# A change to a kernel

A Trainium2 kernel in raw Bass. Each change is traced through the code before it is run; then its result is given, and at the end why.

## The inputs

From the reference program:

~~~python
kernel_name = 'mk_gnn_resnorm_d2_gnn_r32_9b8321'
~~~

The reference program's inputs, by name, type and shape:

~~~text
x: float32 [3125, 128]
src: int32 [103125]
dst: int32 [103125]
edge_type_8: int32 [103125]
edge_weight: float32 [103125]
L0_gnn_conv_w: float32 [3, 128, 128]
L0_gnn_conv_b: float32 [3, 128]
L0_gnn_lin_w: float32 [128, 512]
L0_gnn_lin_b: float32 [128]
L1_gnn_bases: float32 [4, 128, 128]
L1_gnn_w_comp: float32 [8, 4]
~~~

## The kernel

This version passes the check below. Parts that the changes do not touch are left out, as marked.

~~~python
import concourse.bass as bass
from concourse import mybir
from contextlib import ExitStack
def build_program(nc, x, src, dst, etype, eweight, conv_w, conv_b, lin_w, lin_b, bases, w_comp, out):
    fp32, bf16 = mybir.dt.float32, mybir.dt.bfloat16
    i32, u32 = mybir.dt.int32, mybir.dt.uint32
    ALU = mybir.AluOpType
    ACT = mybir.ActivationFunctionType
    AX = mybir.AxisListType
    ds = bass.ds
    P = 128
    N, D = x.shape
    E = src.shape[0]
    LAYERS = conv_w.shape[0]
# ... lines 15 to 23 stand in the diff
    WUSE = WIN - 1
    UB = 5
    NBUK = UB * P
    SSTEP = 165
    NSMP = E // SSTEP // BLK
# ... lines 29 to 31 left out
    CH = 480
# ... lines 33 to 35 left out
    CW = [CH] * (NCH - 1) + [N - CH * (NCH - 1)]
    SW = [CH] * (NCH - 1) + [LASTG * GN]
    COFF = [CH * NBLK * c for c in range(NCH)]
    ADJ = COFF[-1] + NBLK * SW[-1]
    UBT = 4
# ... lines 41 to 51 stand in the diff
            return ctx.enter_context(nc.sbuf_tensor(name, shape, dt))
        def sem(name):
            return ctx.enter_context(nc.semaphore(name))
        arena = sb("arena", [P, ADJ], bf16)
        hT = sb("hT", [P, N], fp32)
        dinv_all = sb("dinv_all", [P, N], fp32)
# ... lines 58 to 71 left out
        flag = sb("flag", [P, 1], i32)
        epst = sb("epst", [P, 1], fp32)
        compB = sb("compB", [P, RELS * NB], fp32)
        adj = arena[:, ADJ // 2:ADJ].bitcast(mybir.dt.float8e5)
        adj_codes = arena[:, ADJ // 2:ADJ].bitcast(mybir.dt.uint8)
# ... lines 77 to 83 stand in the diff
        swin = carve(13056, UB * SSTEP, i32, 4).rearrange("p (b e) -> p b e", b=UB)
        swinf = carve(16384, UB * SSTEP, fp32, 4).rearrange("p (b e) -> p b e", b=UB)
        EW = UB * WIN
        dwin = carve(20480, EW, i32, 4).rearrange("p (b e) -> p b e", b=UB)
        ewin = carve(25600, EW, i32, 4).rearrange("p (b e) -> p b e", b=UB)
        dwf = carve(30720, EW, fp32, 4).rearrange("p (b e) -> p b e", b=UB)
# ... lines 90 to 99 stand in the diff
        inT = carve(117376, TILES, fp32, 4)
        wst = carve(121600, LAYERS * D, fp32, 4).rearrange("p (l d) -> p l d", l=LAYERS)
# ... lines 102 to 108 left out
        totals = carve(47872, 4, fp32, 4)
# ... lines 110 to 115 left out
        RB = CH * NBLK * 2
        h_old = [carve(RB * l, N, fp32, 4) for l in range(LAYERS)]
        basesS = carve(12544, NB * D, fp32, 4).rearrange("p (b d) -> p b d", b=NB)
        srcI = carve(14592, TILES, u32, 4)
        dl = carve(17920, TILES, fp32, 4)
        wE = carve(RB + 12544, TILES, fp32, 4)
        tyE = carve(RB + 15872, TILES, fp32, 4)
        linbB = carve(RB + 19200, D, fp32, 4)
# ... lines 124 to 132 stand in the diff
        iota_w = carve(4 * RB + 19456, WN, fp32, 4)
        iota_wf = carve(4 * RB + 19712, P, fp32, 4)
# ... lines 135 to 140 stand in the diff
        zeros = arena[:, (5 * RB + 20480) // 2:(5 * RB + 20480) // 2 + 512]
        H4 = 12544
        g_h = [carve(H4 * l, N, fp32, 4) for l in range(LAYERS)]
        g_hs = carve(H4 * 3, N, fp32, 4)
        g_iota = carve(H4 * 4, N, fp32, 4)
        g_hot = carve(H4 * 5, N, fp32, 4)
        G0 = H4 * 6
        g_dst, g_src, g_w, g_ty = [carve(G0 + 3328 * a, TILES, dt, 4) for a, dt in enumerate((fp32, u32, fp32, fp32))]
        g_relw = carve(G0 + 4 * 3328, TILES, fp32, 4)
        g_coef = carve(G0 + 5 * 3328, TILES * NB, fp32, 4).rearrange("p (t b) -> p t b", b=NB)
        g_xb = carve(G0 + 33280, NBLK * D, fp32, 4).rearrange("p (s d) -> p s d", s=NBLK)
        g_tab = carve(G0 + 46080, NBLK * D, fp32, 4).rearrange("p (s d) -> p s d", s=NBLK)
        g_rows = carve(G0 + 58880, D, fp32, 4)
        g_linb = carve(G0 + 59392, D, fp32, 4)
        g_bases = carve(G0 + 59904, NB * D, fp32, 4).rearrange("p (b d) -> p b d", b=NB)
# ... lines 156 to 158 left out
        g_idx1 = carve(G0 + 62336, 8, u32, 4)
        g_nop = carve(G0 + 62368, 8, fp32, 4)
# ... lines 161 to 167 stand in the diff
        ps = ctx.enter_context(nc.psum_tensor("ps", [P, 8, 512], fp32))
        s_dst = sem("dst_loaded")
        s_raw = [sem(f"edges_loaded{a}") for a in range(4)]
        s_x = sem("x_loaded")
        s_wl = sem("weights_loaded")
        s_iota = sem("iotas_made")
# ... lines 174 to 189 left out
        s_dl = sem("window_places_ready")
        s_edst = sem("edges_stored")
# ... lines 192 to 208 left out
        s_back = [sem(f"reloaded{r}") for r in range(6)]
        s_xb = sem("x_plus_bias")
        s_lin = sem("lin_ready")
        s_var = sem("variance_ready")
# ... lines 213 to 218 stand in the diff
        s_mu = sem("tile_done")
        s_zero = sem("zeros_made")
        s_fold = sem("chunk_folded")
        s_af = sem("chunk_sum_ready")
        s_fin = sem("chunk_transformed")
        s_fv = sem("chunk_variance")
        s_fs = sem("chunk_std")
        s_y = sem("chunk_normalised")
        s_out = sem("chunk_stored")
# ... lines 228 to 231 left out
        e_ld = sem("g_loaded")
        e_io = sem("g_constants_made")
        e_idx = sem("g_indices_ready")
        e_hot = sem("g_onehots_ready")
        e_ga = [sem(f"g_rows_gathered{p}") for p in range(LAYERS + NB)]
# ... lines 237 to 256 left out
        GG = TPB // 3
# ... lines 258 to 266 left out
        GC = UBT * BLK
        GW = [min(N, GC * (c + 1)) - GC * c for c in range(NUB)]
        PASSES = 1 + LAYERS + NB
        def general_sp(sp):
            sp.wait_ge(s_x1d, 16 * NUB)
# ... lines 272 to 278 stand in the diff
            for l in range(LAYERS):
                sp.wait_ge(e_tc, NUB * (l + 1))
                sp.dma_start(table_d.rearrange("(s p) d -> p s d", p=BLK), g_tab[0:BLK]).then_inc(e_td, 16)
            sp.wait_ge(e_x1, 1)
            sp.dma_start(x1_d.rearrange("(s p) d -> p s d", p=BLK), g_xb[0:BLK]).then_inc(e_x1d, 16)
# ... lines 284 to 286 left out
        def general_pool(pool):
            pool.wait_ge(s_x1d, 16 * NUB)
            nc.gpsimd.iota(g_iota[:, :], pattern=[[1, N]], base=0, channel_multiplier=0, allow_small_or_imprecise_dtypes=True).then_inc(e_io, 1)
            nc.gpsimd.memset(g_rows[:, :], 1.0).then_inc(e_io, 1)
            nc.gpsimd.memset(g_zero[:, :], 0.0).then_inc(e_io, 1)
            nc.gpsimd.memset(g_nop[:, :], 0.0).then_inc(e_nop, 1)
            for p in range(1, PASSES):
                table = table_d if p <= LAYERS else x1_d
# ... lines 295 to 297 left out
                    pool.wait_ge(e_x1d, 16)
                with pool.Fori(0, TILES) as t:
# ... lines 300 to 307 stand in the diff
                ins = nc.scalar.activation(dinv_all[:, GC * c:GC * c + GW[c]], ps[:, c, 0:GW[c]], ACT.Sqrt, bias=onesf[:, 0:1])
                ins.then_inc(e_sq, 1)
            for l in range(LAYERS):
                for c in range(NUB):
                    act.wait_ge(e_min, NUB * l + c + 1)
                    nc.scalar.activation(work[:, 1, 0:GW[c]], work[:, 1, 0:GW[c]], ACT.Exp).then_inc(e_exp, 1)
            for r in range(2):
                act.wait_ge(e_var, r + 1)
                nc.scalar.activation(g_std[0:BLK, 0:NBLK], g_mv[0:BLK, :, 1], ACT.Sqrt, bias=epst[0:BLK, 0:1]).then_inc(e_std, 1)
        def general_dve(dve, link):
            V = nc.vector
# ... lines 319 to 341 stand in the diff
            V.reciprocal(dinv_all[:, :], dinv_all[:, :]).then_inc(e_dinv, 1)
            dve.wait_ge(e_dinv, 1)
            for l in range(LAYERS):
                link(V.tensor_copy(g_h[l][:, :], hT[:, :]))
                V.tensor_tensor(g_hs[:, :], hT[:, :], dinv_all[:, :], ALU.mult).then_inc(e_hs, 1)
                for j in range(NUB):
# ... lines 348 to 351 left out
                    V.tensor_copy(g_tab[0:BLK, b0:b0 + nb, :], ps[0:BLK, 7, 0:nb * D].rearrange("p (s d) -> p s d", d=D)).then_inc(e_tc, 1)
# ... lines 353 to 365 left out
            def take(n, j, into):
                b0, nb = blocks_of(j)[0], len(blocks_of(j))
                dve.wait_ge(e_lin, NUB * n + j + 1)
                o = into[0:BLK, b0:b0 + nb, :]
                V.tensor_tensor(o, ps[0:BLK, 7, 0:nb * D].rearrange("p (s d) -> p s d", d=D), o, ALU.add).then_inc(e_lc, 1)
            def norm(r, v):
                for s in range(NBLK):
                    link(V.bn_stats(g_bn[0:BLK, 0:6], v[0:BLK, s, :]))
                    ins = V.bn_aggr(g_mv[0:BLK, s, :], g_bn[0:BLK, 0:6])
                    ins.then_inc(e_var, 1) if s == NBLK - 1 else link(ins)
                dve.wait_ge(e_std, r + 1)
                link(V.reciprocal(g_std[0:BLK, 0:NBLK], g_std[0:BLK, 0:NBLK]))
                for s in range(NBLK):
                    ins = V.tensor_scalar(v[0:BLK, s, :], v[0:BLK, s, :], g_mv[0:BLK, s, 0:1], g_std[0:BLK, s:s + 1], ALU.subtract, ALU.mult)
                    ins.then_inc((e_x1, e_y)[r], 1) if s == NBLK - 1 else link(ins)
# ... lines 381 to 394 left out
            dve.wait_ge(e_lc, NUB * (1 + NB))
            norm(1, g_tab)
        def general_pe(pe):
            T = nc.tensor
            pe.wait_ge(e_io, 3)
            pe.wait_ge(e_ld, 16 * 8)
            def tiles(p):
                with pe.Fori(0, TILES) as t:
                    if p > 0:
# ... lines 404 to 410 stand in the diff
                for c in range(NUB):
                    last = T.matmul(ps[:, c, 0:GW[c]], g_zero[:, :], g_iota[:, 0:GW[c]],
                                    start=True, stop=False, skip_group_check=True)
                last.then_inc(e_mm, 1)
            clear()
            tiles(0)
            for l in range(LAYERS):
                pe.wait_ge(e_hs, l + 1)
                for j in range(NUB):
# ... lines 420 to 423 left out
                    last.then_inc(e_tab, 1)
# ... lines 425 to 430 left out
            for j in range(NUB):
# ... lines 432 to 440 left out
                last.then_inc(e_lin, 1)
            for b in range(NB):
# ... lines 443 to 447 left out
                for j in range(NUB):
                    pe.wait_ge(e_lc, NUB * (1 + b) + j)
                    for q, s in enumerate(blocks_of(j)):
                        last = T.matmul(ps[0:BLK, 7, D * q:D * (q + 1)], g_hs[:, BLK * s:BLK * (s + 1)], g_bases[:, b, :], start=True, stop=True)
# ... lines 452 to 461 stand in the diff
                sp.dma_start(convb[:, :], conv_b.rearrange("l d -> d l")).then_inc(s_wl, 16)
            sp.dma_start(compB[:, :], w_comp.rearrange("(o r) b -> o (r b)", o=1).broadcast_to([P, RELS * NB])).then_inc(s_wl, 16)
            sp.dma_start(xst[0:BLK], x.rearrange("(s p) d -> p s d", p=BLK)).then_inc(s_x, 16)
            sp.wait_ge(s_dinv, 1)
# ... lines 466 to 472 stand in the diff
            sp.dma_start(dinv_all[:, :], dinv_d[0:N].rearrange("(o n) -> o n", o=1).broadcast_to([P, N])).then_inc(s_dinvl, 16)
# ... lines 474 to 478 left out
            A0 = NCH * (LAYERS - 1)
# ... lines 480 to 491 stand in the diff
            sp.dma_start(xb[0:BLK], x.rearrange("(s p) d -> p s d", p=BLK)).then_inc(s_back[4], 16)
            for j in range(NUB):
# ... lines 494 to 516 stand in the diff
            nc.gpsimd.memset(dwin[:, :, WUSE:WIN], 0).then_inc(s_const, 1)
            nc.gpsimd.memset(ewin[:, :, WUSE:WIN], 0).then_inc(s_const, 1)
            edges_of = [a.rearrange("(n o) -> n o", o=1) for a in (dst, src)]
            pool.wait_ge(s_idxs, 1)
            for b in range(UB):
                nc.gpsimd.indirect_dma_start(out=swin[:, b, :], out_offset=None, in_=edges_of[0],
                                             in_offset=bass.IndirectOffsetOnAxis(ap=idx_s[:, b:b + 1], axis=0)).then_inc(s_swin, 16)
            pool.wait_ge(s_idxw, 1)
            for b in range(UB):
                for a, win in enumerate((dwin, ewin)):
                    nc.gpsimd.indirect_dma_start(out=win[:, b, 0:WUSE], out_offset=None, in_=edges_of[a],
                                                 in_offset=bass.IndirectOffsetOnAxis(ap=idx_w[:, b:b + 1], axis=0)).then_inc(s_bwin, 16)
            for t in range(NUB + 1):
                if t < NUB:
# ... lines 531 to 533 left out
                    nc.gpsimd.tensor_tensor(wk, wk, u[0:BLK, b0:b0 + nb, 0, :], ALU.subtract).then_inc(s_r1, 1)
                if t >= 1:
# ... lines 536 to 538 left out
                    nc.gpsimd.tensor_tensor(u[0:BLK, b0:b0 + nb, 2, :], wk, u[0:BLK, b0:b0 + nb, 1, :], ALU.subtract).then_inc(s_u, 1)
            pool.wait_ge(s_agg, NCH * (LAYERS - 1) + 5)
            nc.gpsimd.iota(iota_w[:, :], pattern=[[1, WN]], base=0, channel_multiplier=0, allow_small_or_imprecise_dtypes=True).then_inc(s_zero, 1)
            nc.gpsimd.memset(carry[:, :], 0.0).then_inc(s_zero, 1)
            pool.wait_ge(s_agg, NCH * (LAYERS - 1) + 6)
            nc.gpsimd.memset(zeros[:, :], 0.0).then_inc(s_zero, 1)
# ... lines 545 to 552 stand in the diff
                        pool.wait_ge(s_x1d, 16 * NUB)
# ... lines 554 to 571 stand in the diff
            def take(dest, rows, cols):
                nonlocal n
                act.wait_ge(s_job, n + 1)
                nc.scalar.copy(dest, ps[0:rows, n % 7, 0:cols]).then_inc(s_ev, 1)
                n += 1
# ... lines 577 to 584 stand in the diff
            act.wait_ge(s_deg, 1)
            nc.scalar.activation(deg[:, :, :], deg[:, :, :], ACT.Sqrt, bias=onesf[:, 0:1]).then_inc(s_sq, 1)
# ... lines 587 to 641 left out
            for j in range(NUB):
                b0, nb = blocks_of(j)[0], len(blocks_of(j))
                act.wait_ge(s_var, j + 1)
                nc.scalar.activation(rstd[0:BLK, b0:b0 + nb], mv[0:BLK, b0:b0 + nb, 1], ACT.Sqrt, bias=epst[0:BLK, 0:1]).then_inc(s_std, 1)
# ... lines 646 to 654 stand in the diff
        def _(dve):
            chain = [0]
            def link(ins):
                chain[0] = chain[0] + 1
                ins.then_inc(s_vch, 1)
                dve.wait_ge(s_vch, chain[0])
            def rolled(lo, hi, links, body):
                start = chain[0]
                with dve.Fori(lo, hi) as i:
                    chain[0] = (i - lo) * links + start
                    body(i)
                chain[0] = start + links * (hi - lo)
            V = nc.vector
            dve.wait_ge(s_iota, 5)
# ... lines 669 to 680 left out
            link(V.tensor_scalar(baseT[:, :], baseT[:, :], MAGIC, float(WBACK), ALU.subtract, ALU.subtract))
            dve.wait_ge(s_swin, 16 * UB)
            link(V.tensor_copy(swinf[:, :, :], swin[:, :, :]))
            for b in range(UB):
                link(V.tensor_scalar(junk[:, 0:SSTEP], swinf[:, b, :], thr_g[:, b:b + 1], None, ALU.is_lt, ALU.add, accum_out=pos[:, 1, b:b + 1]))
            link(V.tensor_tensor(pos[:, 2, :], pos[:, 0, :], pos[:, 1, :], ALU.add))
# ... lines 687 to 697 stand in the diff
            link(V.tensor_copy(dwf[:, :, :], dwin[:, :, :]))
            link(V.tensor_scalar(hif[:, :, :], swf[:, :, :], 0.5, 1.0 / BLK, ALU.add, ALU.mult))
            link(V.tensor_scalar(hif[:, :, :], hif[:, :, :], -0.5, MAGIC, ALU.add, ALU.add))
            link(V.tensor_scalar(hif[:, :, :], hif[:, :, :], MAGIC, None, ALU.subtract))
            V.scalar_tensor_tensor(swf[:, :, :], hif[:, :, :], float(-BLK), swf[:, :, :], ALU.mult, ALU.add).then_inc(s_win, 1)
# ... lines 703 to 705 left out
            V.scalar_tensor_tensor(hif[:, :, :], dwf[:, :, :], float(NBLK), hif[:, :, :], ALU.mult, ALU.add).then_inc(s_win, 1)
# ... lines 707 to 710 left out
            V.tensor_reduce(totals[:, 0:1], deg[:, :, :], AX.XY, ALU.add).then_inc(s_tot, 1)
# ... lines 712 to 794 left out
            L = LAYERS - 1
# ... lines 796 to 808 stand in the diff
                    dve.wait_ge(s_back[4], 16)
                    link(V.tensor_tensor(xb[0:BLK], xb[0:BLK], linbB[0:BLK, None, :].broadcast_to([BLK, NBLK, D]), ALU.add))
                post(L, c)
                if c == 1:
                    dve.wait_ge(s_back[1], 64)
# ... lines 814 to 818 left out
            V.tensor_scalar(totals[:, 2:3], most[:, 7:8], float(CODE8), float(E) / P, ALU.is_lt, ALU.mult).then_inc(s_tot, 1)
# ... lines 820 to 824 left out
            for t in range(NUB + 1):
# ... lines 826 to 836 left out
                if t > 0:
# ... lines 838 to 840 left out
                    for q in range(b0, b0 + nb):
                        ins = V.tensor_scalar(xb[0:BLK, q, :], xb[0:BLK, q, :], mv[0:BLK, q, 0:1], rstd[0:BLK, q:q + 1], ALU.subtract, ALU.mult)
                        ins.then_inc(s_x1, 1) if q == b0 + nb - 1 else link(ins)
            dve.wait_ge(s_x1, NUB)
            dve.wait_ge(s_back[0], 64)
            before = chain[0]
# ... lines 847 to 907 stand in the diff
        @block.tensor
        def _(pe):
            T = nc.tensor
            pe.wait_ge(s_const, 5)
            pe.wait_ge(s_cmp, NSMP)
            for b in range(UB):
                for k in range(NSMP):
                    last = T.matmul(ps[:, 7, b:b + 1], cmp[0:BLK, k, P * b:P * (b + 1)], ones[0:BLK, 0:1], start=(k == 0), stop=(k == NSMP - 1))
            last.then_inc(s_cnt, 1)
            n = 0
            def job(parts):
# ... lines 919 to 921 left out
                for o0, o1, src_ap, rows in parts:
                    last = T.transpose(ps[0:src_ap.shape[1], n % 7, o0:o1], src_ap, ident[0:rows, 0:rows])
                last.then_inc(s_job, 1)
# ... lines 925 to 928 left out
            for a in range(4):
# ... lines 930 to 936 stand in the diff
            pe.wait_ge(s_x, 16)
            for c in range(NCH):
                job([(BLK * q, BLK * (q + 1), xst[0:BLK, 4 * c + q, :], BLK) for q in range(min(4, NBLK - 4 * c))])
            for a, v in enumerate((swf, hif)):
# ... lines 941 to 1033 left out
            for r in range(3):
                pe.wait_ge(s_back[r], (64, 64, 16)[r])
            for j in range(NUB):
# ... lines 1037 to 1039 left out
                for q, s in enumerate(blocks_of(j)):
                    for k in range(LAYERS + 1):
                        hk = h_old[k] if k < LAYERS else hT
                        last = T.matmul(ps[0:BLK, 5 + j % 3, D * q:D * (q + 1)], hk[:, BLK * s:BLK * (s + 1)], linT[:, k, :],
                                        start=(k == 0), stop=(k == LAYERS))
                last.then_inc(s_lin, 1)
            pe.wait_ge(s_flag, 1)
            covered = pe.value_load(flag[0:1, 0:1], min_val=0, max_val=1)
            with pe.If(covered == 1):
# ... lines 1049 to 1084 stand in the diff
        'L0_gnn_lin_b', 'L1_gnn_bases', 'L1_gnn_w_comp']
_OUTS = [((3125, 128), 'float32')]
# ... lines 1087 to 1104 left out
~~~

## The check

Each version is built for the chip and then run in the instruction-level simulator with its race detector on. The run must end, and the outputs must be finite and agree with the reference within bounds. A version can fail by a data race, a semaphore race, a deadlock, NaN or inf, wrong values, a read of memory that it has not written, or a refusal by the build. The simulator fills memory that was never written with NaN and refuses most reads of bytes that still belong to an earlier tile. The race detector takes semaphore waits and drains, with what follows from them, as order. Queue order serves between TensorE's matmuls and transposes, except in the row-tile case below; on another engine it does not order a compute instruction's write after an earlier compute instruction's read, whatever the distance. It also counts as data races, when nothing orders them, two engines on one PSUM bank and 32-partition quadrant, reads included; two matmuls from different row tiles of one tiling mode into one bank and quadrant; and two Pool instructions in which different Q7 cores both read or both write the same 16 partitions, the cores being counted from each operand's start partition. A wait on an engine's compute instruction covers its earlier compute instructions. Most reads of SBUF or PSUM bytes last written under another tensor's name are refused, padding included.

## Change 1, to the kernel above

~~~diff
--- before.py
+++ after.py
@@ -15,9 +15,14 @@
     RELS, NB = w_comp.shape
     BLK = 125
     NBLK = N // BLK
-    TILES = E // BLK
-    TPB = TILES // NBLK
-    assert N == NBLK * BLK and E == TILES * BLK and TILES == TPB * NBLK
+    ROWL = E // BLK
+    TILES = -(-E // P)
+    TPB = 33
+    NCHK = -(-TILES // TPB)
+    LTILES = TILES - TPB * (NCHK - 1)
+    LNODES = N - P * (NCHK - 1)
+    PADN = 4095
+    assert N == NBLK * BLK and E == ROWL * BLK and 0 < LNODES <= P
     BW = 5
     QW = BW * NBLK
     WIN = 256
@@ -41,11 +46,12 @@
     NUB = -(-NBLK // UBT)
     WN = 48
     WBACK = 21
-    LO = [BLK * j // TPB - WBACK for j in range(TPB)]
+    LO = [P * j // TPB - WBACK for j in range(TPB)]
     MAGIC = 12582912.0
     EPS = 1e-5
     BIG = 6 * P
     TAILR = TILES - BIG
+    LEFT = E - (TILES - 1) * P
     ctx = ExitStack()
     with ctx:
         def sb(name, shape, dt):
@@ -77,7 +83,7 @@
         CODE8 = 0x48
         def carve(byte, cols, dt, size):
             return arena[:, byte // 2:(byte + cols * size) // 2].bitcast(dt)
-        dstP = carve(0, TILES, i32, 4)
+        dstP = carve(0, ROWL, i32, 4)
         thr = carve(3300 + 28, NBUK, fp32, 4)
         cmp = arena[:, 3200:3200 + UB * NBUK].rearrange("p (k g) -> p k g", k=UB)
         samp = carve(12800, 32, fp32, 4)
@@ -90,10 +96,10 @@
         swf = carve(35840, EW, fp32, 4).rearrange("p (b e) -> p b e", b=UB)
         hif = carve(40960, EW, fp32, 4).rearrange("p (b e) -> p b e", b=UB)
         junk = carve(46080, 1024, fp32, 4)
-        RAW = 7 * BLK
-        raws = [carve(72000 + 3520 * a, RAW, dt, 4).rearrange("p (b e) -> p b e", b=7)
+        RAW = 7 * P
+        raws = [carve(72000 + 3584 * a, RAW, dt, 4).rearrange("p (b e) -> p b e", b=7)
                 for a, dt in enumerate((i32, i32, i32, fp32))]
-        rawf = [carve(86400 + 3520 * a, RAW, fp32, 4).rearrange("p (b e) -> p b e", b=7) for a in range(3)] + [raws[3]]
+        rawf = [carve(86400 + 3584 * a, RAW, fp32, 4).rearrange("p (b e) -> p b e", b=7) for a in range(3)] + [raws[3]]
         edgeT = [carve(97280 + 3328 * a, TILES, dt, 4) for a, dt in enumerate((fp32, u32, fp32, fp32))]
         baseT = carve(110720, TILES, fp32, 4)
         dlT = carve(114048, TILES, fp32, 4)
@@ -124,9 +130,9 @@
         coef = carve(3 * RB, TILES * NB, fp32, 4).rearrange("p (t b) -> p t b", b=NB)
         relw = carve(3 * RB + 13312, TILES, fp32, 4)
         xb = carve(4 * RB, NBLK * D, fp32, 4).rearrange("p (s d) -> p s d", s=NBLK)
-        acc = carve(4 * RB + 12800, NB * BLK, fp32, 4)
-        carry = carve(4 * RB + 14848, NB * BLK, fp32, 4)
-        aggf = carve(4 * RB + 16896, NB * BLK, fp32, 4).rearrange("p (b n) -> p b n", b=NB)
+        acc = carve(4 * RB + 12800, NB * P, fp32, 4)
+        carry = carve(4 * RB + 14848, NB * P, fp32, 4)
+        aggf = carve(4 * RB + 16896, NB * P, fp32, 4).rearrange("p (b n) -> p b n", b=NB)
         bnst = carve(4 * RB + 18944, UBT * 8, fp32, 4).rearrange("p (t s) -> p t s", t=UBT)
         mv = carve(4 * RB + 19072, NBLK * 2, fp32, 4).rearrange("p (t s) -> p t s", s=2)
         rstd = carve(4 * RB + 19328, NBLK, fp32, 4)
@@ -135,6 +141,7 @@
         ystage = carve(4 * RB + 20480, 2 * D, fp32, 4).rearrange("p (s d) -> p s d", s=2)
         fst = carve(4 * RB + 21504, 16, fp32, 4)
         idxg = carve(4 * RB + 21632, TPB, u32, 4)
+        x1r = carve(2 * RB, NCHK * D, fp32, 4).rearrange("p (s d) -> p s d", s=NCHK)
         gat = carve(5 * RB, TPB * D, fp32, 4).rearrange("p (j d) -> p j d", j=TPB)
         MS = 3
         mov = carve(5 * RB + 17408, MS * NB * WN, fp32, 4).rearrange("p (s b w) -> p s b w", s=MS, b=NB)
@@ -161,7 +168,7 @@
         g_zero = carve(G0 + 62400, P, fp32, 4)
         table_d = nc.dram_tensor("table_scratch", [N, D], fp32, kind="Internal").ap()
         dinv_d = nc.dram_tensor("dinv_scratch", [NBUK * BW], fp32, kind="Internal").ap()
-        edge_d = [nc.dram_tensor(f"edge_scratch{a}", [BLK, TILES], dt, kind="Internal").ap()
+        edge_d = [nc.dram_tensor(f"edge_scratch{a}", [P, TILES], dt, kind="Internal").ap()
                   for a, dt in enumerate((fp32, u32, fp32, fp32, fp32))]
         h_d = [nc.dram_tensor(f"h_scratch{l}", [P, N], fp32, kind="Internal").ap() for l in range(LAYERS)]
         x1_d = nc.dram_tensor("x1_scratch", [N, D], fp32, kind="Internal").ap()
@@ -213,6 +220,8 @@
         s_std = sem("std_ready")
         s_x1 = sem("x1_ready")
         s_x1d = sem("x1_stored")
+        s_x1r = sem("x1_rows_loaded")
+        s_pad = sem("edge_tail_padded")
         s_idx = sem("indices_ready")
         s_g = [sem(f"gathered{g}") for g in range(3)]
         s_m = sem("moving_ready")
@@ -272,7 +281,7 @@
             sp.wait_ge(s_zero, 3)
             sp.dma_start(hT[:, :], h_d[0]).then_inc(e_ld, 16)
             for t, a in ((g_dst, 4), (g_src, 1), (g_w, 3), (g_ty, 2)):
-                sp.dma_start(t[0:BLK], edge_d[a]).then_inc(e_ld, 16)
+                sp.dma_start(t[:, :], edge_d[a]).then_inc(e_ld, 16)
             sp.dma_start(g_bases[:, :, :], bases.rearrange("b i o -> i b o")).then_inc(e_ld, 16)
             sp.dma_start(g_linb[:, :], lin_b.rearrange("(o d) -> o d", o=1).broadcast_to([P, D])).then_inc(e_ld, 16)
             sp.dma_start(g_xb[0:BLK], x.rearrange("(s p) d -> p s d", p=BLK)).then_inc(e_ld, 16)
@@ -300,8 +309,8 @@
                     pool.wait_ge(e_idx, t + (TILES * (p - 1) + 1))
                     pool.wait_ge(e_nop, t + (TILES * (p - 1) + 1))
                     nc.gpsimd.tensor_tensor(g_nop[:, 0:1], epst[:, 0:1], epst[:, 0:1], ALU.add).then_inc(e_nop, 1)
-                    nc.gpsimd.indirect_dma_start(out=g_rows[0:BLK, :], out_offset=None, in_=table,
-                                                 in_offset=bass.IndirectOffsetOnAxis(ap=g_idx1[0:BLK, 0:1], axis=0)).then_inc(e_ga[p - 1], 16)
+                    nc.gpsimd.indirect_dma_start(out=g_rows[:, :], out_offset=None, in_=table,
+                                                 in_offset=bass.IndirectOffsetOnAxis(ap=g_idx1[:, 0:1], axis=0)).then_inc(e_ga[p - 1], 16)
         def general_act(act):
             act.wait_ge(e_mm, TILES + 1)
             for c in range(NUB):
@@ -319,23 +328,23 @@
             dve.wait_ge(e_ld, 16 * 8)
             dve.wait_ge(e_io, 3)
             for r in range(RELS):
-                link(V.scalar_tensor_tensor(g_relw[0:BLK, :], g_ty[0:BLK, :], float(r), g_w[0:BLK, :], ALU.is_equal, ALU.mult))
+                link(V.scalar_tensor_tensor(g_relw[:, :], g_ty[:, :], float(r), g_w[:, :], ALU.is_equal, ALU.mult))
                 for b in range(NB):
-                    k = compB[0:BLK, r * NB + b:r * NB + b + 1]
+                    k = compB[:, r * NB + b:r * NB + b + 1]
                     if r == 0:
-                        link(V.tensor_scalar(g_coef[0:BLK, :, b], g_relw[0:BLK, :], k, None, ALU.mult))
+                        link(V.tensor_scalar(g_coef[:, :, b], g_relw[:, :], k, None, ALU.mult))
                     else:
-                        link(V.scalar_tensor_tensor(g_coef[0:BLK, :, b], g_relw[0:BLK, :], k, g_coef[0:BLK, :, b], ALU.mult, ALU.add))
+                        link(V.scalar_tensor_tensor(g_coef[:, :, b], g_relw[:, :], k, g_coef[:, :, b], ALU.mult, ALU.add))
             def onehots(p):
                 with dve.Fori(0, TILES) as t:
                     dve.wait_ge(e_mm, t + ((TILES + 1) * p + 1))
                     if p > 0:
-                        V.tensor_copy(g_idx1[0:BLK, 0:1], g_src[0:BLK, ds(t, 1)]).then_inc(e_idx, 1)
+                        V.tensor_copy(g_idx1[:, 0:1], g_src[:, ds(t, 1)]).then_inc(e_idx, 1)
                     if p <= LAYERS:
-                        V.tensor_scalar(g_hot[0:BLK, :], g_iota[0:BLK, :], g_dst[0:BLK, ds(t, 1)], None, ALU.is_equal).then_inc(e_hot, 1)
+                        V.tensor_scalar(g_hot[:, :], g_iota[:, :], g_dst[:, ds(t, 1)], None, ALU.is_equal).then_inc(e_hot, 1)
                     else:
-                        co = g_coef[0:BLK, ds(t, 1), p - 1 - LAYERS]
-                        V.tensor_scalar(g_hot[0:BLK, :], g_iota[0:BLK, :], g_dst[0:BLK, ds(t, 1)], co, ALU.is_equal, ALU.mult).then_inc(e_hot, 1)
+                        co = g_coef[:, ds(t, 1), p - 1 - LAYERS]
+                        V.tensor_scalar(g_hot[:, :], g_iota[:, :], g_dst[:, ds(t, 1)], co, ALU.is_equal, ALU.mult).then_inc(e_hot, 1)
                 dve.wait_ge(e_mm, (TILES + 1) * (p + 1))
             onehots(0)
             dve.wait_ge(e_sq, NUB)
@@ -404,7 +413,7 @@
                         pe.wait_ge(e_ga[p - 1], t * 16 + 16)
                     pe.wait_ge(e_hot, t + (TILES * p + 1))
                     for c in range(NUB):
-                        last = T.matmul(ps[:, c, 0:GW[c]], g_rows[0:BLK, :], g_hot[0:BLK, GC * c:GC * c + GW[c]],
+                        last = T.matmul(ps[:, c, 0:GW[c]], g_rows[:, :], g_hot[:, GC * c:GC * c + GW[c]],
                                         start=False, stop=False, skip_group_check=True)
                     last.then_inc(e_mm, 1)
             def clear():
@@ -452,10 +461,13 @@
                     last.then_inc(e_lin, 1)
         @block.sync
         def _(sp):
-            sp.dma_start(dstP[0:BLK, :], dst.rearrange("(p t) -> p t", t=TILES)).then_inc(s_dst, 16)
+            sp.dma_start(dstP[0:BLK, :], dst.rearrange("(p t) -> p t", t=ROWL)).then_inc(s_dst, 16)
             for a, arr in enumerate((dst, src, etype, eweight)):
-                sp.dma_start(raws[a][:, 0:6, :], arr[0:BIG * BLK].rearrange("(b p e) -> p b e", p=P, e=BLK)).then_inc(s_raw[a], 16)
-                sp.dma_start(raws[a][0:TAILR, 6, :], arr[BIG * BLK:E].rearrange("(p e) -> p e", e=BLK)).then_inc(s_raw[a], 16)
+                sp.dma_start(raws[a][:, 0:6, :], arr[0:BIG * P].rearrange("(b p e) -> p b e", p=P, e=P)).then_inc(s_raw[a], 16)
+            sp.wait_ge(s_pad, 4)
+            for a, arr in enumerate((dst, src, etype, eweight)):
+                sp.dma_start(raws[a][0:TAILR - 1, 6, :], arr[BIG * P:E - LEFT].rearrange("(p e) -> p e", e=P)).then_inc(s_raw[a], 16)
+                sp.dma_start(raws[a][TAILR - 1:TAILR, 6, 0:LEFT], arr[E - LEFT:E].rearrange("(p e) -> p e", e=LEFT)).then_inc(s_raw[a], 16)
             sp.dma_start(wst, conv_w.rearrange("l o i -> o l i")).then_inc(s_wl, 16)
             sp.dma_start(lst, lin_w).then_inc(s_wl, 16)
             with nc.allow_non_contiguous_dma(reason="three short columns"):
@@ -466,7 +478,7 @@
             sp.dma_start(dinv_d.rearrange("(b p k) -> p b k", p=P, k=BW), deg[:, :, :]).then_inc(s_dinvd, 16)
             sp.wait_ge(s_dl, 1)
             for a, t in enumerate((dlT, edgeT[1], edgeT[2], edgeT[3], edgeT[0])):
-                sp.dma_start(edge_d[a], t[0:BLK, :]).then_inc(s_edst, 16)
+                sp.dma_start(edge_d[a], t[:, :]).then_inc(s_edst, 16)
             sp.wait_ge(s_dinvd, 16)
             with nc.allow_non_contiguous_dma(reason="a column per row block"):
                 sp.dma_start(dinv_col[0:BLK, :], dinv_d[0:N].rearrange("(s p) -> p s", p=BLK)).then_inc(s_dinvl, 16)
@@ -480,12 +492,12 @@
             sp.wait_ge(s_edst, 80)
             sp.wait_ge(s_hs, 16 * LAYERS)
             sp.dma_start(h_old[0], h_d[0]).then_inc(s_back[0], 16)
-            sp.dma_start(srcI[0:BLK], edge_d[1]).then_inc(s_back[0], 16)
-            sp.dma_start(dl[0:BLK], edge_d[0]).then_inc(s_back[0], 16)
+            sp.dma_start(srcI[:, :], edge_d[1]).then_inc(s_back[0], 16)
+            sp.dma_start(dl[:, :], edge_d[0]).then_inc(s_back[0], 16)
             sp.dma_start(basesS[:, :, :], bases.rearrange("b i o -> i b o")).then_inc(s_back[0], 16)
             sp.dma_start(h_old[1], h_d[1]).then_inc(s_back[1], 16)
-            sp.dma_start(wE[0:BLK], edge_d[3]).then_inc(s_back[1], 16)
-            sp.dma_start(tyE[0:BLK], edge_d[2]).then_inc(s_back[1], 16)
+            sp.dma_start(wE[:, :], edge_d[3]).then_inc(s_back[1], 16)
+            sp.dma_start(tyE[:, :], edge_d[2]).then_inc(s_back[1], 16)
             sp.dma_start(linbB[:, :], lin_b.rearrange("(o d) -> o d", o=1).broadcast_to([P, D])).then_inc(s_back[1], 16)
             sp.dma_start(h_old[2], h_d[2]).then_inc(s_back[2], 16)
             sp.wait_ge(s_agg, A0 + 3)
@@ -494,23 +506,31 @@
                 b0, b1 = blocks_of(j)[0], blocks_of(j)[-1] + 1
                 sp.wait_ge(s_x1, j + 1)
                 sp.dma_start(x1_d[b0 * BLK:b1 * BLK, :].rearrange("(s p) d -> p s d", p=BLK), xb[0:BLK, b0:b1, :]).then_inc(s_x1d, 16)
-            out_v = out.rearrange("(s p) d -> s p d", p=BLK)
+            FULL = P * (NCHK - 1)
+            out_v = out[0:FULL, :].rearrange("(s p) d -> s p d", p=P)
             sp.wait_ge(s_flag, 1)
             covered = sp.value_load(flag[0:1, 0:1], min_val=0, max_val=1)
             with sp.If(covered == 1):
-                with sp.Fori(0, NBLK) as c:
+                sp.wait_ge(s_x1d, 16 * NUB)
+                sp.dma_start(x1r[:, 0:NCHK - 1, :], x1_d[0:FULL, :].rearrange("(s p) d -> p s d", p=P)).then_inc(s_x1r, 16)
+                sp.dma_start(x1r[0:LNODES, NCHK - 1, :], x1_d[FULL:N, :]).then_inc(s_x1r, 16)
+                with sp.Fori(0, NCHK - 1) as c:
                     sp.wait_ge(s_y, c + 1)
-                    sp.dma_start(out_v[ds(c, 1), :, :].rearrange("s p d -> (s p) d"), ystage[0:BLK, 0, :]).then_inc(s_out, 16)
-                sp.wait_ge(s_out, 16 * NBLK)
+                    sp.dma_start(out_v[ds(c, 1), :, :].rearrange("s p d -> (s p) d"), ystage[:, 0, :]).then_inc(s_out, 16)
+                sp.wait_ge(s_y, NCHK)
+                sp.dma_start(out[FULL:N, :], ystage[0:LNODES, 0, :]).then_inc(s_out, 16)
+                sp.wait_ge(s_out, 16 * NCHK)
             with sp.Else():
                 general_sp(sp)
         @block.gpsimd
         def _(pool):
+            for a in range(4):
+                nc.gpsimd.memset(raws[a][:, 6, :], PADN if a == 0 else 0).then_inc(s_pad, 1)
             nc.gpsimd.iota(thr[:, :], pattern=[[BW, NBUK]], base=0, channel_multiplier=0, allow_small_or_imprecise_dtypes=True).then_inc(s_iota, 1)
             nc.gpsimd.iota(thr_g[:, :], pattern=[[BW * P, UB]], base=0, channel_multiplier=BW, allow_small_or_imprecise_dtypes=True).then_inc(s_iota, 1)
             nc.gpsimd.iota(iota_f[:, :], pattern=[[1, P]], base=0, channel_multiplier=-1, allow_small_or_imprecise_dtypes=True).then_inc(s_iota, 1)
             nc.gpsimd.iota(iota_v[:, :, :], pattern=[[1, P], [0, 8]], base=0, channel_multiplier=0, allow_small_or_imprecise_dtypes=True).then_inc(s_iota, 1)
-            nc.gpsimd.iota(baseT[:, :], pattern=[[BLK, TILES]], base=0, channel_multiplier=0, allow_small_or_imprecise_dtypes=True).then_inc(s_iota, 1)
+            nc.gpsimd.iota(baseT[:, :], pattern=[[P, TILES]], base=0, channel_multiplier=0, allow_small_or_imprecise_dtypes=True).then_inc(s_iota, 1)
             nc.gpsimd.memset(ones[:, :], 1.0).then_inc(s_const, 1)
             nc.gpsimd.memset(onesf[:, :], 1.0).then_inc(s_const, 1)
             nc.gpsimd.memset(epst[:, :], EPS).then_inc(s_const, 1)
@@ -545,8 +565,8 @@
             pool.wait_ge(s_flag, 1)
             covered = pool.value_load(flag[0:1, 0:1], min_val=0, max_val=1)
             with pool.If(covered == 1):
-                def gathers(c, first):
-                    for g in range(3):
+                def gathers(c, first, count=TPB):
+                    for g in range(-(-count // GG)):
                         pool.wait_ge(s_idx, 3 * c + g + 1)
                         if not first:
                             pool.wait_ge(s_mu, TPB * c - TPB + GG * (g + 1))
@@ -554,18 +574,19 @@
                         if not first or g:
                             pool.wait_ge(s_pch, c * 3 + g)
                         nc.gpsimd.tensor_tensor(fst[:, 12:13], epst[:, 0:1], epst[:, 0:1], ALU.add).then_inc(s_pch, 1)
-                        for j in range(GG * g, GG * (g + 1)):
-                            nc.gpsimd.indirect_dma_start(out=gat[0:BLK, j, :], out_offset=None, in_=x1_d,
-                                                         in_offset=bass.IndirectOffsetOnAxis(ap=idxg[0:BLK, j:j + 1], axis=0)).then_inc(s_g[g], 16)
+                        for j in range(GG * g, min(count, GG * (g + 1))):
+                            nc.gpsimd.indirect_dma_start(out=gat[:, j, :], out_offset=None, in_=x1_d,
+                                                         in_offset=bass.IndirectOffsetOnAxis(ap=idxg[:, j:j + 1], axis=0)).then_inc(s_g[g], 16)
                 gathers(0, True)
-                with pool.Fori(1, NBLK) as c:
+                with pool.Fori(1, NCHK - 1) as c:
                     gathers(c, False)
+                gathers(NCHK - 1, False, count=LTILES)
             with pool.Else():
                 general_pool(pool)
         @block.scalar
         def _(act):
             for a in range(3):
-                act.wait_ge(s_raw[a], 32)
+                act.wait_ge(s_raw[a], 48)
                 nc.scalar.copy(rawf[a][:, 0:6, :], raws[a][:, 0:6, :]).then_inc(s_rawf, 1)
                 nc.scalar.copy(rawf[a][0:TAILR, 6, :], raws[a][0:TAILR, 6, :]).then_inc(s_rawf, 1)
             n = 0
@@ -577,8 +598,8 @@
             take(wT[:, :, :].rearrange("p l d -> p (l d)"), P, LAYERS * D)
             take(linT[:, :, :].rearrange("p l d -> p (l d)"), P, (LAYERS + 1) * D)
             for a in range(4):
-                take(edgeT[a][0:BLK, 0:512], BLK, 512)
-                take(edgeT[a][0:BLK, 512:TILES], BLK, TILES - 512)
+                take(edgeT[a][:, 0:512], P, 512)
+                take(edgeT[a][:, 512:TILES], P, TILES - 512)
             for c in range(NCH):
                 w = min(N, 500 * (c + 1)) - 500 * c
                 take(hT[:, 500 * c:500 * c + w], P, w)
@@ -646,9 +667,9 @@
             act.wait_ge(s_flag, 1)
             covered = act.value_load(flag[0:1, 0:1], min_val=0, max_val=1)
             with act.If(covered == 1):
-                with act.Fori(0, NBLK) as c:
+                with act.Fori(0, NCHK) as c:
                     act.wait_ge(s_fv, c + 1)
-                    nc.scalar.activation(fst[0:BLK, 8:9], fst[0:BLK, 7:8], ACT.Sqrt, bias=epst[0:BLK, 0:1]).then_inc(s_fs, 1)
+                    nc.scalar.activation(fst[:, 8:9], fst[:, 7:8], ACT.Sqrt, bias=epst[:, 0:1]).then_inc(s_fs, 1)
             with act.Else():
                 general_act(act)
         @block.vector
@@ -687,11 +708,11 @@
             link(V.tensor_scalar(pos[:, 2, :], pos[:, 2, :], float(E - WUSE), None, ALU.min))
             V.tensor_copy(idx_w[:, :], pos[:, 2, :]).then_inc(s_idxw, 1)
             dve.wait_ge(s_ev, 10)
-            link(V.tensor_tensor(dlT[0:BLK, :], edgeT[0][0:BLK, :], baseT[0:BLK, :], ALU.subtract))
+            link(V.tensor_tensor(dlT[:, :], edgeT[0][:, :], baseT[:, :], ALU.subtract))
             link(V.memset(totals[:, :], 0.0))
-            link(V.tensor_scalar(inT[0:BLK, :], dlT[0:BLK, :], 0.0, None, ALU.is_ge))
-            V.scalar_tensor_tensor(baseT[0:BLK, :], dlT[0:BLK, :], float(WN), inT[0:BLK, :], ALU.is_lt, ALU.mult,
-                                   accum_out=totals[0:BLK, 1:2]).then_inc(s_dl, 1)
+            link(V.tensor_scalar(inT[:, :], dlT[:, :], 0.0, None, ALU.is_ge))
+            V.scalar_tensor_tensor(baseT[:, :], dlT[:, :], float(WN), inT[:, :], ALU.is_lt, ALU.mult,
+                                   accum_out=totals[:, 1:2]).then_inc(s_dl, 1)
             dve.wait_ge(s_const, 5)
             dve.wait_ge(s_bwin, 32 * UB)
             link(V.tensor_copy(swf[:, :, :], ewin[:, :, :]))
@@ -796,13 +817,13 @@
             parts(L)
             dve.wait_ge(s_hs, 16 * LAYERS)
             def relation(r):
-                link(V.scalar_tensor_tensor(relw[0:BLK, :], tyE[0:BLK, :], float(r), wE[0:BLK, :], ALU.is_equal, ALU.mult))
+                link(V.scalar_tensor_tensor(relw[:, :], tyE[:, :], float(r), wE[:, :], ALU.is_equal, ALU.mult))
                 for b in range(NB):
-                    s = compB[0:BLK, r * NB + b:r * NB + b + 1]
+                    s = compB[:, r * NB + b:r * NB + b + 1]
                     if r == 0:
-                        link(V.tensor_scalar(coef[0:BLK, :, b], relw[0:BLK, :], s, None, ALU.mult))
+                        link(V.tensor_scalar(coef[:, :, b], relw[:, :], s, None, ALU.mult))
                     else:
-                        link(V.scalar_tensor_tensor(coef[0:BLK, :, b], relw[0:BLK, :], s, coef[0:BLK, :, b], ALU.mult, ALU.add))
+                        link(V.scalar_tensor_tensor(coef[:, :, b], relw[:, :], s, coef[:, :, b], ALU.mult, ALU.add))
             done = 0
             for c in range(NCH):
                 if c == NCH - 1:
@@ -847,61 +868,65 @@
             dve.wait_ge(s_flag, 1)
             covered = dve.value_load(flag[0:1, 0:1], min_val=0, max_val=1)
             with dve.If(covered == 1):
-                def indices(c, g):
-                    V.tensor_copy(idxg[0:BLK, GG * g:GG * (g + 1)], srcI[0:BLK, ds(c * TPB + GG * g, GG)]).then_inc(s_idx, 1)
+                def indices(c, g, count=TPB):
+                    w = min(count, GG * (g + 1)) - GG * g
+                    V.tensor_copy(idxg[:, GG * g:GG * g + w], srcI[:, ds(c * TPB + GG * g, w)]).then_inc(s_idx, 1)
                 for g in range(3):
                     indices(0, g)
                 dve.wait_ge(s_zero, 3)
+                dve.wait_ge(s_x1r, 32)
                 def moving(c, j, first):
                     if not first:
                         dve.wait_ge(s_mu, c * TPB + (j - MS + 1))
-                    V.scalar_tensor_tensor(mov[0:BLK, j % MS, :, :], iota_w[0:BLK, None, :].broadcast_to([BLK, NB, WN]),
-                                           dl[0:BLK, ds(c * TPB + j, 1)],
-                                           coef[0:BLK, ds(c * TPB + j, 1), :].rearrange("p t b -> p (t b)")[:, :, None].broadcast_to([BLK, NB, WN]),
+                    V.scalar_tensor_tensor(mov[:, j % MS, :, :], iota_w[:, None, :].broadcast_to([P, NB, WN]),
+                                           dl[:, ds(c * TPB + j, 1)],
+                                           coef[:, ds(c * TPB + j, 1), :].rearrange("p t b -> p (t b)")[:, :, None].broadcast_to([P, NB, WN]),
                                            ALU.is_equal, ALU.mult).then_inc(s_m, 1)
-                def fold(c):
-                    dve.wait_ge(s_mu, c * TPB + TPB)
-                    link(V.tensor_tensor(acc[:, :], ps[:, 0, 0:NB * BLK], carry[:, :], ALU.add))
-                    V.tensor_copy(carry[:, :], ps[:, 1, 0:NB * BLK]).then_inc(s_fold, 1)
+                def fold(c, count=TPB):
+                    dve.wait_ge(s_mu, c * TPB + count)
+                    link(V.tensor_tensor(acc[:, :], ps[:, 0, 0:NB * P], carry[:, :], ALU.add))
+                    V.tensor_copy(carry[:, :], ps[:, 1, 0:NB * P]).then_inc(s_fold, 1)
                     dve.wait_ge(s_fold, c + 1)
                 def stats(c):
                     dve.wait_ge(s_fin, c + 1)
-                    yv = ystage[0:BLK, 1, :]
-                    link(V.tensor_tensor(yv, ps[0:BLK, 3, 0:D], xb[0:BLK, ds(c, 1), :].rearrange("p s d -> p (s d)"), ALU.add))
-                    link(V.bn_stats(fst[0:BLK, 0:6], yv))
-                    V.memset(fst[0:BLK, 10:11], 0.0)
-                    V.bn_aggr(fst[0:BLK, 6:8], fst[0:BLK, 0:6]).then_inc(s_fv, 1)
+                    yv = ystage[:, 1, :]
+                    link(V.tensor_tensor(yv, ps[:, 3, 0:D], x1r[:, ds(c, 1), :].rearrange("p s d -> p (s d)"), ALU.add))
+                    link(V.bn_stats(fst[:, 0:6], yv))
+                    V.memset(fst[:, 10:11], 0.0)
+                    V.bn_aggr(fst[:, 6:8], fst[:, 0:6]).then_inc(s_fv, 1)
                 def norm(c, first):
                     dve.wait_ge(s_fs, c + 1)
-                    link(V.reciprocal(fst[0:BLK, 9:10], fst[0:BLK, 8:9]))
+                    link(V.reciprocal(fst[:, 9:10], fst[:, 8:9]))
                     if not first:
                         dve.wait_ge(s_out, c * 16)
-                    V.tensor_scalar(ystage[0:BLK, 0, :], ystage[0:BLK, 1, :], fst[0:BLK, 6:7], fst[0:BLK, 9:10], ALU.subtract, ALU.mult).then_inc(s_y, 1)
+                    V.tensor_scalar(ystage[:, 0, :], ystage[:, 1, :], fst[:, 6:7], fst[:, 9:10], ALU.subtract, ALU.mult).then_inc(s_y, 1)
                     dve.wait_ge(s_y, c + 1)
-                def chunk(c, head, second=False, tail=True):
-                    for j in range(TPB):
+                def chunk(c, head, second=False, count=TPB, following=TPB):
+                    at_stats, at_norm = (17, 21) if count == TPB else (11, 13)
+                    for j in range(count):
                         moving(c, j, head and j < MS)
                         if j == 1 and not head:
                             fold(c - 1)
                         if j == 8 and not head:
                             dve.wait_ge(s_mu, c * TPB + 6)
-                            V.tensor_tensor(aggf[:, :, :].rearrange("p b n -> p (b n)"), ps[:, 2, 0:NB * BLK], acc[:, :], ALU.add).then_inc(s_af, 1)
-                        if j == 17 and not head:
+                            V.tensor_tensor(aggf[:, :, :].rearrange("p b n -> p (b n)"), ps[:, 2, 0:NB * P], acc[:, :], ALU.add).then_inc(s_af, 1)
+                        if j == at_stats and not head:
                             stats(c - 1)
-                        if j == 21 and not head:
+                        if j == at_norm and not head:
                             norm(c - 1, second)
-                        for g in range(3):
-                            if tail and j == min(GG * g + 5, TPB - 1):
+                        for g in range(-(-following // GG)):
+                            if j == min(GG * g + 5, TPB - 1):
                                 dve.wait_ge(s_g[g], 16 * GG * (c + 1))
-                                indices(c + 1, g)
+                                indices(c + 1, g, following)
                 chunk(0, True)
                 chunk(1, False, second=True)
-                rolled(2, NBLK - 1, 4, lambda c: chunk(c, False))
-                chunk(NBLK - 1, False, tail=False)
-                fold(NBLK - 1)
+                rolled(2, NCHK - 2, 4, lambda c: chunk(c, False))
+                chunk(NCHK - 2, False, following=LTILES)
+                chunk(NCHK - 1, False, count=LTILES, following=0)
+                fold(NCHK - 1, LTILES)
                 V.tensor_copy(aggf[:, :, :].rearrange("p b n -> p (b n)"), acc[:, :]).then_inc(s_af, 1)
-                stats(NBLK - 1)
-                norm(NBLK - 1, False)
+                stats(NCHK - 1)
+                norm(NCHK - 1, False)
             with dve.Else():
                 chain[0] = before
                 general_dve(dve, link)
@@ -930,7 +955,7 @@
                 if a < 3:
                     pe.wait_ge(s_rawf, 2 * a + 2)
                 else:
-                    pe.wait_ge(s_raw[3], 32)
+                    pe.wait_ge(s_raw[3], 48)
                 job([(P * b, P * (b + 1), rawf[a][:, b, :], P) for b in range(4)])
                 job([(P * b, P * (b + 1), rawf[a][:, 4 + b, :], P) for b in range(2)]
                     + [(2 * P, 2 * P + TAILR, rawf[a][0:TAILR, 6, :], TAILR)])
@@ -1049,36 +1074,37 @@
                 pe.wait_ge(s_zero, 3)
                 pe.wait_ge(s_x1, NUB)
                 NPREV = sum(1 for j in range(TPB) if LO[j] < 0)
-                def tile(c, j):
+                def tile(c, j, count):
                     if j % GG == 0:
-                        pe.wait_ge(s_g[j // GG], 16 * GG * (c + 1))
+                        pe.wait_ge(s_g[j // GG], c * (16 * GG) + 16 * min(GG, count - j))
                     pe.wait_ge(s_m, c * TPB + (j + 1))
-                    cuts = [(2, LO[j], min(0, LO[j] + WN)), (0, max(0, LO[j]), min(BLK, LO[j] + WN)), (1, max(BLK, LO[j]), LO[j] + WN)]
-                    off = {0: 0, 1: -BLK, 2: BLK}
+                    cuts = [(2, LO[j], min(0, LO[j] + WN)), (0, max(0, LO[j]), min(P, LO[j] + WN)), (1, max(P, LO[j]), LO[j] + WN)]
+                    off = {0: 0, 1: -P, 2: P}
                     for bank, a, b in cuts:
                         if a >= b:
                             continue
-                        o = ps[:, bank, 0:NB * BLK].rearrange("p (b n) -> p b n", b=NB)[:, :, a + off[bank]:b + off[bank]]
-                        last = T.matmul(o, gat[0:BLK, j, :], mov[0:BLK, j % MS, :, a - LO[j]:b - LO[j]], start=False, stop=False, skip_group_check=True)
+                        o = ps[:, bank, 0:NB * P].rearrange("p (b n) -> p b n", b=NB)[:, :, a + off[bank]:b + off[bank]]
+                        last = T.matmul(o, gat[:, j, :], mov[:, j % MS, :, a - LO[j]:b - LO[j]], start=False, stop=False, skip_group_check=True)
                     last.then_inc(s_mu, 1)
                 def finish(c):
                     pe.wait_ge(s_af, c + 1)
                     for b in range(NB):
-                        last = T.matmul(ps[0:BLK, 3, 0:D], aggf[:, b, :], basesS[:, b, :], start=(b == 0), stop=(b == NB - 1))
+                        last = T.matmul(ps[:, 3, 0:D], aggf[:, b, :], basesS[:, b, :], start=(b == 0), stop=(b == NB - 1))
                     last.then_inc(s_fin, 1)
-                def chunk(c, head):
+                def chunk(c, head, count=TPB):
                     if not head:
                         pe.wait_ge(s_fold, c)
                     for bank in (2, 0, 1):
-                        T.matmul(ps[:, bank, 0:NB * BLK], zeros[:, 0:P], zeros[:, 0:NB * BLK], start=True, stop=False, skip_group_check=True)
-                    for j in range(TPB):
-                        tile(c, j)
-                        if j == 12 and not head:
+                        T.matmul(ps[:, bank, 0:NB * P], zeros[:, 0:P], zeros[:, 0:NB * P], start=True, stop=False, skip_group_check=True)
+                    for j in range(count):
+                        tile(c, j, count)
+                        if j == min(12, count - 5) and not head:
                             finish(c - 1)
                 chunk(0, True)
-                with pe.Fori(1, NBLK) as c:
+                with pe.Fori(1, NCHK - 1) as c:
                     chunk(c, False)
-                finish(NBLK - 1)
+                chunk(NCHK - 1, False, LTILES)
+                finish(NCHK - 1)
             with pe.Else():
                 general_pe(pe)
 _INS = ['x', 'src', 'dst', 'edge_type_8', 'edge_weight', 'L0_gnn_conv_w', 'L0_gnn_conv_b', 'L0_gnn_lin_w',
~~~

### Trace

1. The diff, hunk by hunk.
- Constants: edge tiles go from BLK=125 to P=128 rows; `ROWL`, `TILES`, `TPB = 33`, `NCHK`, `LTILES`, `LNODES`, `PADN`; `LO`, `LEFT`.
- Carves: `dstP`, `raws`, `rawf`, `acc`/`carry`/`aggf`, new `x1r` at 2*RB; `edge_d` gets P rows; new semaphores `s_x1r`, `s_pad`.
- General path: 128-partition operands.
- SP: raw loads in three DMAs after `s_pad`; edge stores and reloads on 128 partitions; `x1r` loads; 24 full output stores and one short one.
- Pool: four pad memsets, `baseT` iota step 128, `gathers` with a count.
- ACT: `s_raw` 48, `take` of 128 rows, 128-row Sqrt.
- DVE: dlT, coef, indices, moving, fold, stats, norm, chunk with counts.
- PE: `s_raw[3]` 48; tile, finish and chunk with counts.

2. Numbers. The old `dstP` of TILES*4 bytes ended by 3300, so 825 columns; E = 825*125 = 103125, N = 3125, NBLK = 25. Then TILES = ceil(103125/128) = 806, NCHK = 25, LTILES = 806-792 = 14, LNODES = 53, TAILR = 38, LEFT = 103125-103040 = 85. GG = 11. `basesS` spans 12544 to 14592, so NB = 4. RB = 24000.

3. Do the carves still fit? `raws`: 72000+4*3584 = 86336, below 86400. `rawf`: 86400+3*3584 = 97152, below 97280. `acc`, `carry`, `aggf` are 2048 bytes each: 12800, 14848, 16896, ending at 18944, where `bnst` starts. In PSUM, NB*P = 512 fp32 fills one bank exactly, and `zeros` has 512 columns. Closed.

4. Are the padded raw bytes written before use? Pool's memset of `raws[a][:, 6, :]` increments `s_pad`; SP has `sp.wait_ge(s_pad, 4)` before the two tail DMAs. Those cover rows 0..36 (37*128 = 4736 = 103040-98304) and row 37 columns 0..84. The first DMA touches only blocks 0..5. Three DMAs give 48, and ACT and PE wait 48. ACT's copy of rows 0..37 therefore sees memset bytes or DMA bytes, all ordered.

5. Do the pads change values? They carry dst 4095, src 0, weight 0. Tile 805 has base 103040//33-21 = 3101, so dl = 994, outside 0..47: the in-window count stays E. In the general path 4095 matches no `g_iota` entry below 3125. Source 0 is a legal row.
For real edges, tile t = 33c+j has base floor(128t/33)-21 = 128c+LO[j], matching PE's `LO`. The rounding of `baseT` is partly left out; its divisor TPB remains 33.

6. Transposes: out is 128 rows, and the tail gives columns 256..293, so `take(edgeT[a][:, 512:TILES], P, TILES - 512)` reads 294 columns, all written. Ten takes still meet `dve.wait_ge(s_ev, 10)`. `dlT`, `edge_d`, `srcI`, `dl`, `wE`, `tyE` are then full on 128 partitions; 806*4 = 3224 fits each gap of at least 3328.

7. Does `x1r` overwrite live data? It covers 48000..60800, over `h_old[2]` (48000..60500). PE reads `h_old[2]` for the lin matmuls, which feed `s_lin`, the DVE work and `s_x1`; SP waits `s_x1` per store and then `s_x1d` at 16*NUB before loading. All lin matmuls precede the last `s_x1`, though DVE's own wait on `s_lin` is in lines left out. DVE waits `s_x1r` 32 before any stats. Two DMAs share that semaphore, but only the full total is awaited, which the Trainium skill's DMA page makes sound.

8. What does stats(24) read on partitions 53..127 of `x1r[:, 24, :]`? Slot 24 spans offsets 12288..12800. Up to 12500 it holds `h_old[2]`, loaded on all 128 partitions. The last 300 bytes hold what that part of the arena held before. The lines that last wrote them are left out. Any result there stays within its own partition in bn_stats, bn_aggr and Sqrt, and only `ystage[0:LNODES, 0, :]` is stored. No printed line makes these bytes unwritten; a residual risk remains.

9. Gathers. First: c=0 waits `s_idx` 1,2,3. Middle c=12: 37,38,39 and `s_mu` 374, 385, 396. Last c=24: two groups, `s_idx` 73 and 74, `s_mu` 770 and 781, `s_pch` 72 and 73. DVE's chunk(23, following=14) makes exactly two index groups, at j=5 (11 wide) and j=16 (3 wide, columns 803..805), after `s_g` reached 176*24. So 72+2 increments meet the waits. PE in chunk 24 waits 24*176+176 on `s_g[0]` and 24*176+48 on `s_g[1]`: three gathers, exact.

10. Could the short chunk deadlock? DVE at j=8 of chunk 24 waits `s_mu` 798 and posts `s_af` 24. PE runs `finish(23)` after tile min(12, 9) = 9, which needs `s_m` 802, posted at DVE j=9. DVE j=11 waits `s_mu` 801 for its slot, then `s_fin` 24 in stats(23). PE tile 9 has its moving operand, so finish runs. At j=13 the slot wait is 803, PE tile 10 already has its operand, and norm(23) waits `s_fs` 24 and `s_out` 368. Every producer is ahead of its waiter.

11. Is PSUM shared at one time? Bank 2 is written for LO[j]<0: j=0..5 (LO[5] = -2, LO[6] = 2), and DVE reads it after `s_mu` c*33+6. Banks 0 and 1 are read in fold before `s_fold`, on which PE's clearing matmuls wait; the next clear of bank 2 also follows that DVE read through fold. Bank 3 is rewritten only after `s_af`, later on DVE than the preceding stats. In the last chunk LO[13]+48 = 77, so bank 1 stays zero and fold copies zeros. The Trainium skill's PSUM page asks for the first matmul to reset the bits; the clearing matmul with `start=True` does, over all 512 columns.

12. Link counts: the `rolled(2, NCHK - 2, 4, ...)` body has one link in fold, two in stats, one in norm: 4. Chunks 2..22 roll, 23 and 24 are unrolled. `s_fv`, `s_y`, `s_fs` reach 25; ACT loops 25 times.

13. Reuse: `mov` slots line up since 33 mod 3 is 0. `acc` read at j=8 is followed by links in stats before the next fold. `aggf` is rewritten after `s_fin`. `ystage` slot 0 is held by `s_out` c*16, with one store in flight; the last store has 53 rows, FULL = 3072.

14. Weighing: waits, spaces and values agree throughout. The riskiest new access is the `x1r` read, closed by `dve.wait_ge(s_x1r, 32)` for stored rows; its unloaded rows are discarded by the 53-row store. The forecast is a pass, with those leftover bytes as the main doubt.

Verdict before the run: it passes the check (chance of passing: 80 in 100).

### Result

The version passed the check. It also gave the right result on a Trainium2 chip.

## Why change 1 passed

A near version failed with a data race:

~~~text
RaceCondition: Serialization hazard (Pool instruction with Q7 core 0 writing SBUF partitions 32-47 then Pool instruction with Q7 core 2 writing SBUF partitions 32-47): the earlier instruction is Pool instruction #8 and engine Pool is only synchronized with Pool instructions through #4 when the current instruction issues; two Q7 cores both reading, or both writing, the same 16 SBUF partitions at the same time can corrupt data and hang the Pool engine (seen on trn2 hardware). Make the Pool engine wait for the earlier instruction's completion before it issues the current one.
Earlier instruction:
[cut]
~~~

From that version to this one:

~~~diff
--- before.py
+++ after.py
@@ -526,5 +526,5 @@
         def _(pool):
             for a in range(4):
-                nc.gpsimd.memset(raws[a][32:64, 6, :], PADN if a == 0 else 0).then_inc(s_pad, 1)
+                nc.gpsimd.memset(raws[a][:, 6, :], PADN if a == 0 else 0).then_inc(s_pad, 1)
             nc.gpsimd.iota(thr[:, :], pattern=[[BW, NBUK]], base=0, channel_multiplier=0, allow_small_or_imprecise_dtypes=True).then_inc(s_iota, 1)
             nc.gpsimd.iota(thr_g[:, :], pattern=[[BW * P, UB]], base=0, channel_multiplier=BW, allow_small_or_imprecise_dtypes=True).then_inc(s_iota, 1)
~~~

The place where this change could most easily have broken is the added pad fill on Pool: `nc.gpsimd.memset(raws[a][:, 6, :], PADN if a == 0 else 0)`, followed by the existing iotas with no Pool wait between them. The deciding rule comes from the message: two Pool instructions in which different Q7 cores write the same 16 partitions need a wait. The cores are counted from the operand's start partition. The Trainium skill's GPSIMD page adds that consecutive Pool instructions are no barrier between cores.

In this version the memset operands start at partition 0, as do the operands of `thr`, `thr_g` and the other full-height iotas. Core 2 therefore writes partitions 32 to 47 in all of them, and each core runs its own share in order.

The near version filled `raws[a][32:64, 6, :]`. Its start moves core 0 onto partitions 32 to 47, while a following full-height instruction puts core 2 there. That is the message's pair. The earlier instruction is a pad memset, since only these differ from the version that passed and core 0 reaches partition 32 only from an operand that starts there. The later one is likely the `thr` iota, though the message names no buffers. The narrow range would still have covered the bytes that matter, since the short DMA row is row 37 and rows 0 to 36 are fully loaded. So the full range protects the core mapping, and the data did not need it.

The trace in hindsight. The forecast was right. One phrase is false: step 1 puts all three raw loads after `s_pad`, but the DMA of blocks 0 to 5 stands before `sp.wait_ge(s_pad, 4)`, and only the two tail DMAs follow it, as step 4 says. The gap is in step 4: it tests the pad memsets only against the DMAs, through `sp.wait_ge(s_pad, 4)`, and ACT's copy, and never asks which Q7 cores write which partitions beside the Pool instructions that follow, where the near version broke. Steps 9 to 11 carry most of the forecast; the short chunk's counts recompute as written (`s_idx` 74, `s_mu` 798, `s_fin` 24). Step 5 leaves the `baseT` rounding, step 7 the DVE wait on `s_lin`, and step 8 the last 300 bytes of slot 24 to left-out lines. The pass settles these for the checker's run, and the correct chip result supports the values.

